# A change to a kernel

A Trainium2 kernel in raw Bass. Each change is traced through the code before it is run; then its result is given, and at the end why.

## The inputs

From the reference program:

~~~python
kernel_name = 'mk_gnn_preln_d1_gnn_r32_d9c630'
~~~

The reference program's inputs, by name, type and shape:

~~~text
x: float32 [500, 256]
src: int32 [16500]
dst: int32 [16500]
edge_attr_128: float32 [16500, 128]
edge_weight: float32 [16500]
L0_gnn_w1: float32 [256, 64]
L0_gnn_b1: float32 [64]
L0_gnn_kw1: float32 [128, 32]
L0_gnn_kb1: float32 [32]
L0_gnn_kw2: float32 [32, 4160]
L0_gnn_kb2: float32 [4160]
L0_gnn_w2: float32 [64, 256]
L0_gnn_b2: float32 [256]
L0_gnn_g_in: float32 [256]
L0_gnn_be_in: float32 [256]
L0_gnn_m_in: float32 [256]
L0_gnn_v_in: float32 [256]
L0_gnn_g_msg: float32 [64]
L0_gnn_be_msg: float32 [64]
L0_gnn_m_msg: float32 [64]
L0_gnn_v_msg: float32 [64]
L0_gnn_g_upd: float32 [64]
L0_gnn_be_upd: float32 [64]
L0_gnn_m_upd: float32 [64]
L0_gnn_v_upd: float32 [64]
L0_gnn_g_out: float32 [256]
L0_gnn_be_out: float32 [256]
L0_gnn_m_out: float32 [256]
L0_gnn_v_out: float32 [256]
~~~

## The kernel

This version passes the check below. Parts that the changes do not touch are left out, as marked.

~~~python
import concourse.bass as bass
from concourse import mybir
from contextlib import ExitStack
N, D, E, H, KH, DE = 500, 256, 16500, 64, 32, 128
P = 128
TILES = -(-E // P)
QT = 4
HT = QT // 2
GQ = 4
GT = QT * GQ
GROUPS = TILES // GT
assert TILES == GROUPS * GT + 1
FQUADS = GROUPS * GQ
QUADS = FQUADS + 1
PAIRS = 2 * FQUADS + 1
HALVES = 4
WIN = 2 * HALVES
C1 = KH + 1
RW = HALVES * C1
TW = RW + WIN
ODD_B, MAIN, EVEN_B = 0, 2, C1 + 2
CA = EVEN_B + 2
AW = N // 2 + HALVES - 1
NC, NP = 4, N // 4
SETTLED = 5
UPD_PART = 3
UPDATES = 6
SWEEPS = -(-N // WIN)
LEAD = 3
SPEC = 2
BEFORE = LEAD + 1
EDGE_STEPS = BEFORE + GROUPS - LEAD
SLOTS = LEAD + 1
FULL_NP = 112
AM_SPLIT = CA // 2
K_EVEN, K_ODD, K_BLOCKS = C1, C1 + 1, C1 + 2
K_PARTS = (0, 9, 18, 27, K_BLOCKS)
UPD_STEPS = 1 + (C1 + 1) // 2
WARM_FRONT = 28
K_LOADS = 16 * (len(K_PARTS) - 1)
YQ_BEFORE = LEAD * GQ + 1
SRC_PARTS = (GQ, GQ, 2 * GQ, 2 * GQ, 2 * GQ)
SRC_BEHIND = (LEAD, LEAD + 2, LEAD + 3)
assert sum(SRC_PARTS) == FQUADS
BN_EPS = LN_EPS = 1e-5
MID = (WIN - 1) / 2
SETS = 6
IN, MSG, UPD, OUT = slice(0, 2), 2, 3, slice(4, 6)
COLS = 5 * SETS + 1
PARAMS = 2 * H + KH + COLS + TILES + P + NC + H
def gnn_kernel(nc, x, src_row, src_first, src_dst, params, ea_t, kmat, w2t, out):
    fp32, bf16, i16, i32, u32 = (mybir.dt.float32, mybir.dt.bfloat16, mybir.dt.int16, mybir.dt.int32,
                                 mybir.dt.uint32)
    ALU = mybir.AluOpType
    ACT = mybir.ActivationFunctionType
    AX = mybir.AxisListType
    ds = bass.ds
    table = nc.dram_tensor("m_table", (2 * N, P), fp32).ap()
    with ExitStack() as ctx:
        def sb(name, shape, dt=fp32):
            return ctx.enter_context(nc.sbuf_tensor(name, shape, dt))
        def pb(name, shape, dt=fp32):
            return ctx.enter_context(nc.psum_tensor(name, shape, dt))
        def sem(name):
            return ctx.enter_context(nc.semaphore(name))
# ... lines 66 to 78 left out
            (last - P - NC - TILES, last - P - NC),
            (last - P - NC, last - NC),
            (last - NC, last),
            (last, PARAMS)))
        kb1c = colp[:, COLS - 1:COLS]
        kbd = sb("kbd", [P, K_BLOCKS, H])
        w2t_s = sb("w2t_s", [P, 2, P])
        var = sb("var", [P, SETS])
        sd = sb("sd", [P, SETS])
        rs = sb("rs", [P, SETS])
        nt = sb("nt", [P, SETS])
        scl = sb("scl", [P, SETS])
        bia = sb("bia", [P, SETS])
        w2e = sb("w2e", [P, D])
        shift = sb("shift", [P, D])
        diag = sb("diag", [P, 2, 2, P])
        ones_wide = sb("ones_wide", [P, P])
        yr = sb("yr", [P, 2, QT * P])
        zero = sb("zero", [P, 1])
        st = sb("st", [NP, NC, 6])
        mv = sb("mv", [NP, NC, 2])
        lv = sb("lv", [NP, NC])
        lsd = sb("lsd", [NP, NC])
        lrs = sb("lrs", [NP, NC])
        lnt = sb("lnt", [NP, NC])
        lnb = sb("lnb", [NP, NC])
        h = sb("h", [NP, NC, D])
        lit = sb("lit", [P, 2, N])
        mt = sb("mt", [P, N // 2])
        m3 = sb("m3", [NP, NC, 3, H], bf16)
        mrem = sb("mrem", [NP, NC, H])
        mrem2 = sb("mrem2", [NP, NC, H])
        mtab = sb("mtab", [NP, NC, 2, P])
        nid = sb("nid", [P, NC, HT * P], i16)
        odd = sb("odd", [P, 2, TILES], i32)
        par_i, tpar_i = odd[:, 0, :], odd[:, 1, :]
        par = sb("par", [P, TILES, 2])
        gidx = sb("gidx", [P, TILES], i32)
        base = sb("base", [P, TILES])
        half_f = sb("half_f", [1, TILES - 1 + GT])
        half_i = sb("half_i", [1, TILES - 1 + GT], i32)
        rel = sb("rel", [P, TILES])
        base_i = sb("base_i", [P, TILES], i32)
        rel_i = sb("rel_i", [P, TILES], i32)
        off = rel
        worst = sb("worst", [P, 1])
        bad = sb("bad", [P, 1])
        back_in = sb("back_in", [P, TILES - SETTLED * GT])
        late = sb("late", [P, 1])
        ones = sb("ones", [P, 1])
        root_of_one = sb("root_of_one", [P, 1])
        flag = sb("flag", [1, 1], i32)
        wsel = sb("wsel", [P, TILES, 2, HALVES])
        wa = sb("wa", [P, TILES, HALVES])
        rsb = sb("rsb", [P, TILES, KH])
        rq = sb("rq", [P, GQ, QT, H])
        ohx = sb("ohx", [NP, SPEC, NC, HT * P], bf16)
        oh = sb("oh", [NP, GQ, NC, HT * P], bf16)
        sg = sb("sg", [P, GQ, HT, P])
        sm = sb("sm", [P, 2, HT, 2, H])
        rhs = sb("rhs", [P, 2, QT, C1, HALVES])
        am = sb("am", [P, CA, AW])
        idle = sb("idle", [P, 512], bf16)
        updt = lit[:, 0, 0:N // 2]
        usum = lit[:, 1, :].rearrange("p (c b n) -> p c b n", c=2, b=2)
        outs = h[:].rearrange("p (c b) d -> p c b d", b=2)
        pf = pb("pf", [P, 2, 512])
        pr = pb("pr", [P, 2, 512])
        pa = pb("pa", [P, 4, 512])
        ld = {k: sem("ld_" + k) for k in ("x", "first", "src0", "src1", "src2", "src3", "src4", "ends", "k", "w2", "prm",
                                          "ea_last")}
        ea_pre = [sem(f"ea_pre{i}") for i in range(2 * LEAD)]
        ea_in = [sem(f"ea_in{i}") for i in range(GROUPS - LEAD)]
        gathered = [sem(f"gathered{i}") for i in range(GQ)]
        dv = sem("dv")
        win_step = sem("win_step")
        cleared = sem("cleared")
        ones_ready = sem("ones_ready")
        idle_ready = sem("idle_ready")
        stats_ready = sem("stats_ready")
        roots_ready = sem("roots_ready")
        scales_ready = sem("scales_ready")
        h_ready = sem("h_ready")
        h_last_ready = sem("h_last_ready")
        hT_ready = sem("hT_ready")
        li_ready = sem("li_ready")
        z_ready = sem("z_ready")
        mt_ready = sem("mt_ready")
        mT_ready = sem("mT_ready")
        m3_ready = sem("m3_ready")
        mT_again = sem("mT_again")
        mtab_ready = sem("mtab_ready")
        table_sent = sem("table_sent")
        ids_ready = sem("ids_ready")
        bad_ready = sem("bad_ready")
        nid_ready = sem("nid_ready")
        flag_ready = sem("flag_ready")
        odd_ready = sem("odd_ready")
        index_step = sem("index_step")
        places_ready = sem("places_ready")
        gather_may_start = sem("gather_may_start")
        y_made = sem("y_made")
        y_rectified = sem("y_rectified")
        y_turned = sem("y_turned")
        edge_taken = sem("edge_taken")
        r_ready = sem("r_ready")
        onehot_ready = sem("onehot_ready")
        extra_ready = sem("extra_ready")
        front_done = sem("front_done")
        sm_ready = sem("sm_ready")
        rhs_ready = sem("rhs_ready")
        back_done = sem("back_done")
        added = sem("added")
        sweep_done = sem("sweep_done")
        first_half_made = sem("first_half_made")
        u_done = sem("u_done")
        halves_copied = sem("halves_copied")
        halves_summed = sem("halves_summed")
        updt_ready = sem("updt_ready")
        diag_ready = sem("diag_ready")
        shift_ready = sem("shift_ready")
        xb_ready = sem("xb_ready")
        w2e_ready = sem("w2e_ready")
        out_mm = sem("out_mm")
        out_ready = sem("out_ready")
        out_sent = sem("out_sent")
        block = ctx.enter_context(nc.Block())
        def y_bank(number):
            return pa[:, 2, :] if number == 1 else pr[:, 0, :]
        def out_bank(rows):
            return pf[0:NP, 1 - rows, rows * D:(rows + 1) * D] if rows < 2 else pa[0:NP, rows, 0:D]
        def load_flag(eng):
            eng.wait_ge(flag_ready, 1)
            return eng.value_load(flag[0:1, 0:1], min_val=0, max_val=P)
# ... lines 213 to 232 left out
        def _(sp):
# ... lines 234 to 236 left out
            def load_src(part):
                cols = slice(sum(SRC_PARTS[:part]) * HT * P, sum(SRC_PARTS[:part + 1]) * HT * P)
                sp.dma_start(srcb[:, cols], src_row[:, cols].to_broadcast([P, SRC_PARTS[part] * HT * P])
                             ).then_inc(ld[f"src{part}"], 16)
# ... lines 241 to 252 left out
            for g in range(LEAD + 1, GROUPS):
                sp.wait_ge(y_made, YQ_BEFORE + (g - LEAD) * GQ)
                sp.dma_start(ea[:, g % SLOTS, :], ea_t[:, g * GT * P:(g + 1) * GT * P]).then_inc(ea_in[g - LEAD], 16)
                blocks = slice(K_PARTS[g - SLOTS], K_PARTS[g - SLOTS + 1])
                sp.dma_start(kbd[:, blocks, :], kmat[:, blocks, :]).then_inc(ld["k"], 16)
                if g in SRC_BEHIND:
                    load_src(2 + SRC_BEHIND.index(g))
# ... lines 260 to 264 left out
        def _(pool):
            nc.gpsimd.memset(am[:, 0:AM_SPLIT, :], 0.0).then_inc(cleared, 1)
            def step(ins):
                done[0] += 1
                ins.then_inc(index_step, 1)
                pool.wait_ge(index_step, done[0])
            done = [0]
            pool.wait_ge(ld["ends"], 16)
            pool.wait_ge(odd_ready, 1)
            step(nc.gpsimd.tensor_tensor(base_i[:], tile_i, tpar_i, ALU.subtract))
            step(nc.gpsimd.tensor_tensor(rel_i[:], dste, base_i[:], ALU.subtract))
            nc.gpsimd.tensor_copy(rel[:], rel_i[:]).then_inc(places_ready, 1)
            step(nc.gpsimd.tensor_copy(base[:], base_i[:]))
            step(nc.gpsimd.tensor_copy(par[:, :, 1], par_i))
            nc.gpsimd.tensor_scalar(par[:, :, 0], par[:, :, 1], -1.0, 1.0, ALU.mult, ALU.add)
            step(nc.gpsimd.tensor_scalar(gidx[:], srce, 2.0, None, ALU.mult))
            step(nc.gpsimd.tensor_tensor(gidx[:], gidx[:], par_i, ALU.add))
            nc.gpsimd.tensor_scalar(half_f[:, 0:SETTLED * GT], base[0:1, 0:SETTLED * GT], 0.5, None, ALU.mult)
            step(nc.gpsimd.tensor_scalar(half_f[:, SETTLED * GT:TILES], base[0:1, SETTLED * GT:], 0.5, float(NP),
                                         ALU.mult, ALU.max))
            nc.gpsimd.tensor_copy(half_i[:], half_f[:]).then_inc(ids_ready, 1)
# ... lines 286 to 308 left out
        def _(act):
# ... lines 310 to 313 left out
            nc.scalar.copy(am[:, AM_SPLIT:, :], zero[:].unsqueeze(2).to_broadcast([P, CA - AM_SPLIT, AW])
                           ).then_inc(cleared, 1)
            def rectify(number, quads, buf, bank, parts=P, width=QT * P):
                act.wait_ge(y_made, quads)
                nc.scalar.activation(buf[0:parts, 0:width], bank[0:parts, 0:width], ACT.Relu,
                                     bias=kb1c[0:parts]).then_inc(y_rectified, 1)
            def store_r(t0, number, tiles=GT):
                act.wait_ge(y_turned, number + 1)
                if tiles == GT:
                    nc.scalar.copy(rsb[:, ds(t0, GT), :].rearrange("p (j i) c -> p i j c", i=QT),
                                   pr[:, 1, :].rearrange("p (i j c) -> p i j c", i=QT, j=GQ)).then_inc(edge_taken, 1)
                else:
                    nc.scalar.copy(rsb[:, t0, :], pr[:, 1, 0:KH]).then_inc(edge_taken, 1)
# ... lines 327 to 331 left out
            def node_numbers(pair):
                at = slice(2 * pair, 2 * pair + 2)
                nc.scalar.copy(nid[:, at, :], pcols[:, at].unsqueeze(2).to_broadcast([P, 2, HT * P])).then_inc(nid_ready, 1)
# ... lines 335 to 345 left out
            act.wait_ge(z_ready, 1)
            nc.scalar.activation(mt[:], pa[:, 0, 0:N // 2], ACT.Relu, scale=scl[:, MSG:MSG + 1],
                                 bias=bia[:, MSG:MSG + 1]).then_inc(mt_ready, 1)
            rectify(0, GQ, yr[:, 0], y_bank(0))
            act.wait_ge(mT_again, 1)
            mp = pa[0:NP, 3, 0:NC * H].rearrange("p (c k) -> p c k", k=H)
            for b in range(2):
                ins = nc.scalar.copy(mtab[:, :, b, b * H:(b + 1) * H], mp)
# ... lines 354 to 359 left out
            def sweep(s):
                f0, p0, t0 = s * FQUADS, s * PAIRS, s * TILES
                first_sweep = isinstance(s, int)
                def take_r(tile, qi, slot, tiles=QT, first=False):
                    if not first:
                        act.wait_ge(back_done, p0 + 2 * (qi - 3))
                    nc.scalar.copy(rq[:, slot, 0:tiles, 0:KH], rsb[:, ds(tile, tiles), :]).then_inc(r_ready, 1)
                def place_messages(qi, tile, pq, first=False):
                    act.wait_ge(front_done, f0 + (qi + 1))
# ... lines 369 to 397 left out
                            store_r((LEAD - 1) * GT, LEAD - 1)
                        if early and q == 1:
                            store_r(TILES - 1, LEAD, 1)
                        if edge and q == 2:
                            act.wait_ge(y_turned, g - 1 + BEFORE)
                            rectify(g - 1 + BEFORE, g * GQ + YQ_BEFORE, yr[:, 1], y_bank(0))
                        if edge and q == GQ - 1:
                            store_r(g * GT + (LEAD - 1) * GT, g - 1 + BEFORE)
                act.wait_ge(edge_taken, 1 if first_sweep else EDGE_STEPS)
                for q in range(2):
                    take_r(q * QT, q, q, first=True)
                place_messages(0, HT, 0, first=True)
                if first_sweep:
                    for a in range(2):
                        for j, v in enumerate((scl, bia)):
                            ins = nc.scalar.activation(diag[:, j, a, :], ident, ACT.Copy, scale=v[:, 4 + a:5 + a])
                    ins.then_inc(diag_ready, 1)
                    rectify(2, 3 * GQ, yr[:, 0], y_bank(2))
                    store_r(GT, 1)
                group(0, first=True, early=first_sweep)
                if first_sweep:
                    with act.Fori(1, GROUPS - LEAD + 1) as g:
                        group(g, edge=True)
                    with act.Fori(GROUPS - LEAD + 1, GROUPS - 1) as g:
                        group(g)
                else:
                    with act.Fori(1, GROUPS - 1) as g:
                        group(g)
                group(GROUPS - 1, last=True)
            act.wait_ge(ids_ready, 1)
            sweep(0)
            missed = load_flag(act)
            def ending():
                for c in range(2):
                    act.wait_ge(u_done, c + 1)
                    nc.scalar.copy(usum[:, c], pr[:, :, c * P:c * P + NP]).then_inc(halves_copied, 1)
                    act.wait_ge(halves_summed, c + 1)
                    nc.scalar.activation(updt[:, c * NP:(c + 1) * NP], pf[:, c, 0:NP], ACT.Relu,
                                         scale=scl[:, UPD:UPD + 1], bias=bia[:, UPD:UPD + 1]).then_inc(updt_ready, 1)
                for c in range(2):
                    act.wait_ge(out_ready, 2 * c + 2)
                    act.dma_start(out_rows_of[rest, c], outs[rest, c]).then_inc(out_sent, 16)
            finish(act, missed, sweep, ending)
        @block.vector
        def _(dve):
            done = [0]
            def step(ins):
                done[0] += 1
                ins.then_inc(dv, 1)
                dve.wait_ge(dv, done[0])
            def inverse_root(r, s, v, t):
                step(nc.vector.reciprocal(r, s))
                step(nc.vector.scalar_tensor_tensor(out=t, in0=r, scalar=-0.5, in1=r, op0=ALU.mult, op1=ALU.mult))
                step(nc.vector.tensor_tensor(t, t, v, ALU.mult))
                step(nc.vector.scalar_tensor_tensor(out=r, in0=t, scalar=1.5, in1=r, op0=ALU.add, op1=ALU.mult))
            nc.vector.memset(idle[:], 0.0).then_inc(idle_ready, 1)
            nc.vector.memset(zero[:], 0.0)
            nc.vector.memset(ones[:], 1.0).then_inc(ones_ready, 1)
            nc.vector.memset(ones_wide[:], 1.0)
            nc.vector.memset(mtab[:], 0.0)
            nc.vector.memset(half_f[:], 0.0)
            step(nc.vector.memset(rq[:], 0.0))
            nc.vector.memset(rq[:, :, :, KH:C1], 1.0)
            dve.wait_ge(ld["x"], 32)
            for c in range(NC):
                ins = nc.vector.bn_stats(st[:, c, :], xs[:, c // 2, c % 2, :])
            step(ins)
            for c in range(NC):
                ins = nc.vector.bn_aggr(mv[:, c, :], st[:, c, :])
            step(ins)
            nc.vector.tensor_scalar_add(lv[:], mv[:, :, 1], LN_EPS).then_inc(stats_ready, 1)
            dve.wait_ge(ld["prm"], 16)
            nc.vector.tensor_scalar_add(var[:], colp[:, 3 * SETS:4 * SETS], BN_EPS).then_inc(stats_ready, 1)
            dve.wait_ge(ld["ends"], 16)
            nc.vector.tensor_single_scalar(odd[:], ends[:, 1:3, :], 1, op=ALU.bitwise_and).then_inc(odd_ready, 1)
            dve.wait_ge(roots_ready, 1)
            dve.wait_ge(stats_ready, 2)
            inverse_root(lrs[:], lsd[:], lv[:], lnt[:])
            nc.vector.scalar_tensor_tensor(out=lnb[:], in0=mv[:, :, 0], scalar=-1.0, in1=lrs[:], op0=ALU.mult,
                                           op1=ALU.mult).then_inc(scales_ready, 1)
            dve.wait_ge(scales_ready, 1)
            end = NC - 1
            step(nc.vector.tensor_scalar(h[:, end, :], xs[:, end // 2, end % 2, :], lrs[:, end:NC], lnb[:, end:NC],
                                         ALU.mult, ALU.add))
            nc.vector.tensor_scalar_max(h[:, end, :], h[:, end, :], 0.0).then_inc(h_last_ready, 1)
            dve.wait_ge(roots_ready, 2)
            inverse_root(rs[:], sd[:], var[:], nt[:])
            step(nc.vector.tensor_tensor(scl[:], colp[:, 0:SETS], rs[:], ALU.mult))
            step(nc.vector.tensor_tensor(nt[:], colp[:, 2 * SETS:3 * SETS], colp[:, 4 * SETS:5 * SETS], ALU.subtract))
            step(nc.vector.tensor_tensor(nt[:], nt[:], scl[:], ALU.mult))
            nc.vector.tensor_tensor(bia[:], colp[:, SETS:2 * SETS], nt[:], ALU.subtract).then_inc(scales_ready, 1)
            def slot_weights():
                for a in range(HALVES):
                    for b in range(2):
                        ins = nc.vector.scalar_tensor_tensor(out=wsel[:, :, b, a], in0=rel[:],
                                                             scalar=float(2 * a + b), in1=we[:],
                                                             op0=ALU.is_equal, op1=ALU.mult)
                return ins
            def half_weights():
                return nc.vector.tensor_tensor(wa[:], wsel[:, :, 0, :], wsel[:, :, 1, :], ALU.add)
            def make_m3():
                dve.wait_ge(mT_ready, 1)
                mp = pa[0:NP, 1, 0:NC * H].rearrange("p (c k) -> p c k", k=H)
                nc.vector.tensor_copy(m3[:, :, 0, :], mp).then_inc(m3_ready, 1)
                dve.wait_ge(m3_ready, 1)
                step(nc.vector.tensor_tensor(mrem[:], mp, m3[:, :, 0, :], ALU.subtract))
                nc.vector.tensor_copy(m3[:, :, 1, :], mrem[:]).then_inc(m3_ready, 1)
                dve.wait_ge(m3_ready, 2)
                step(nc.vector.tensor_tensor(mrem2[:], mrem[:], m3[:, :, 1, :], ALU.subtract))
                nc.vector.tensor_copy(m3[:, :, 2, :], mrem2[:]).then_inc(m3_ready, 1)
            def mark_far():
                step(nc.vector.tensor_scalar_add(off[:], rel[:], -MID))
                step(nc.vector.tensor_tensor(off[:], off[:], off[:], ALU.mult))
                step(nc.vector.reduce_max(worst[:], off[:], AX.X))
            def mark_misses():
                nc.vector.tensor_scalar(back_in[:], base[:, SETTLED * GT:], float(2 * NP), None, ALU.is_lt)
                step(nc.vector.tensor_scalar(bad[:], worst[:], MID * MID + 0.5, None, ALU.is_gt))
                step(nc.vector.reduce_max(late[:], back_in[:], AX.X))
                nc.vector.tensor_tensor(bad[:], bad[:], late[:], ALU.max).then_inc(bad_ready, 1)
            regs = [dve.alloc_register(f"half{t}") for t in range(GT + 1)]
            def sweep(s):
                f0, q0, p0, a0 = s * FQUADS, s * QUADS, s * PAIRS, s * TILES
                first_sweep = isinstance(s, int)
                def one_hot(qi, slot, chunks=range(NC), first=False):
                    if chunks[0] == 0 and not first:
                        dve.wait_ge(front_done, f0 + (qi - 3))
                    n, at = len(chunks), slice(chunks[0], chunks[-1] + 1)
                    ins = nc.vector.tensor_tensor(
                        oh[:, slot, at, :],
                        srcb[0:NP, ds(qi * (HT * P), HT * P)].unsqueeze(1).to_broadcast([NP, n, HT * P]),
                        nid[0:NP, at, :], ALU.is_equal)
                    if chunks[-1] == NC - 1:
                        ins.then_inc(onehot_ready, 1)
                def outer(t0, qi, q, h, tiles=HT, first=False):
                    if h == 0:
                        dve.wait_ge(r_ready, q0 + (qi + 1))
                    if not first:
                        dve.wait_ge(back_done, p0 + 2 * (qi - 2) + (h + 1))
                    at = slice(h * HT, h * HT + tiles)
                    nc.vector.tensor_tensor(
                        rhs[:, q % 2, at], rq[:, q % GQ, at, 0:C1].unsqueeze(3).to_broadcast([P, tiles, C1, HALVES]),
                        wa[:, ds(t0 + h * HT, tiles), :].unsqueeze(2).to_broadcast([P, tiles, C1, HALVES]),
                        ALU.mult).then_inc(rhs_ready, 1)
                def load_places(t0):
                    dve.reg_load(regs[:], half_i[0:1, ds(t0, GT + 1)])
                def places(first, tiles=QT):
                    return [dve.snap(r, min_val=0, max_val=AW - HALVES) for r in regs[first:first + tiles]]
                def add(place, qi, q, t, first=False):
                    if t % HT == 0:
                        dve.wait_ge(back_done, p0 + 2 * qi + (t // HT + 1))
                    if not (first and t == 0 and first_sweep):
                        dve.wait_ge(added, a0 + QT * qi + t)
                    blocks = slice(ODD_B, EVEN_B) if t % 2 else slice(MAIN, CA)
                    win = am[:, blocks, ds(place, HALVES)]
                    got = pa[:, 2 * (q % 2) + t // HT, t % HT * TW:(t % HT + 1) * TW]
                    nc.vector.tensor_tensor(win, win, got.rearrange("p (c a) -> p c a", a=HALVES),
                                            ALU.add).then_inc(added, 1)
# ... lines 555 to 571 left out
                def extra_one_hot(q):
                    nc.vector.tensor_tensor(
                        ohx[:, q], srcx[0:NP, q * HT * P:(q + 1) * HT * P].unsqueeze(1).to_broadcast([NP, NC, HT * P]),
                        nid[0:NP], ALU.is_equal).then_inc(extra_ready, 1)
                def add_shift(c):
                    dve.wait_ge(shift_ready, 1)
                    nc.vector.tensor_tensor(xs[:, c], xs[:, c], shift[0:NP].unsqueeze(1).to_broadcast([NP, 2, D]), ALU.add
                                            ).then_inc(xb_ready, 1)
                def first_outers(q):
                    for h in range(2):
                        outer(q * QT, q, q, h, first=True)
                if first_sweep:
                    dve.wait_ge(places_ready, 1)
                    step(slot_weights())
                    dve.wait_ge(nid_ready, 2)
                    dve.wait_ge(ld["first"], 16)
# ... lines 588 to 590 left out
                    make_m3()
                    step(half_weights())
                    one_hot(1, 1, first=True)
                    extra_one_hot(1)
# ... lines 595 to 620 left out
                dve.wait_ge(added, a0 + TILES)
            sweep(0)
            dve.sem_inc(sweep_done, 1)
            missed = load_flag(dve)
            def ending():
                dve.wait_ge(xb_ready, 2)
                for c in range(NC):
                    dve.wait_ge(out_mm, c + 1)
                    nc.vector.tensor_tensor(outs[:, c // 2, c % 2, :], xs[:, c // 2, c % 2, :],
                                            out_bank(c), ALU.add).then_inc(out_ready, 1)
            with dve.If(missed < 1):
                ending()
            with dve.Else():
                dve.wait_ge(first_half_made, 1)
                nc.vector.memset(am[:], 0.0)
                nc.vector.memset(base[:], float(-WIN))
                nc.vector.memset(half_f[:], float(-HALVES)).then_inc(win_step, 1)
                with dve.Fori(1, SWEEPS + 1) as s:
                    dve.wait_ge(sweep_done, s)
                    dve.wait_ge(win_step, s * 4 - 3)
                    nc.vector.tensor_scalar_add(half_f[:], half_f[:], float(HALVES))
                    nc.vector.tensor_scalar_add(base[:], base[:], float(WIN)).then_inc(win_step, 1)
                    dve.wait_ge(win_step, s * 4 - 2)
                    nc.vector.tensor_copy(half_i[:], half_f[:])
                    nc.vector.tensor_tensor(rel[:], dste, base[:], ALU.subtract).then_inc(win_step, 1)
                    dve.wait_ge(win_step, s * 4 - 1)
                    slot_weights().then_inc(win_step, 1)
                    dve.wait_ge(win_step, s * 4)
                    half_weights().then_inc(win_step, 1)
                    dve.wait_ge(win_step, s * 4 + 1)
                    sweep(s)
                    dve.sem_inc(sweep_done, 1)
                ending()
            dve.end_ifs()
        @block.tensor
        def _(pe):
            def edge_quad(j, ea_quad, bank, width=QT * P):
                nc.tensor.matmul(bank[j * KH:(j + 1) * KH, 0:width], kw1s, ea_quad, start=True, stop=True,
                                 tile_position=(0, j * KH)).then_inc(y_made, 1)
            def turn(number, buf, parts=P, tiles=QT):
                pe.wait_ge(y_rectified, number + 1)
                if not isinstance(number, int) or number > 0:
                    pe.wait_ge(edge_taken, number)
                for i in range(tiles):
                    ins = nc.tensor.transpose(pr[:, 1, i * P:i * P + parts], buf[0:parts, i * P:(i + 1) * P],
                                              ident[0:parts, 0:parts])
                ins.then_inc(y_turned, 1)
            def early_quads(g, quads):
                for j in quads:
                    if j % 2 == 0:
                        pe.wait_ge(ea_pre[2 * g + j // 2], 16)
                    edge_quad(j, ea[:, g, j * QT * P:(j + 1) * QT * P], y_bank(g))
            def keep_busy(times, bank):
                for i in range(times):
                    nc.tensor.matmul(bank, idle[:, 0:P], idle[:], start=True, stop=True)
            pe.wait_ge(idle_ready, 1)
            keep_busy(WARM_FRONT, pa[:, 3, :])
            pe.wait_ge(ld["prm"], 16)
            for i, c in enumerate((0, 1, NC - 1, 2)):
                if c == NC - 1:
                    pe.wait_ge(h_last_ready, 1)
                else:
                    pe.wait_ge(h_ready, c + 1)
                at = (c % 2 * 2 + c // 2) * NP
                for a in range(2):
                    ins = nc.tensor.transpose(pf[:, a, at:at + NP], h[:, c, a * P:(a + 1) * P],
                                              ident[0:NP, 0:NP])
            ins.then_inc(hT_ready, 1)
            for a in range(2):
                pe.wait_ge(li_ready, a + 1)
                for b in range(2):
                    ins = nc.tensor.matmul(pa[b * H:(b + 1) * H, 0, 0:N // 2], w1s[:, a * H:(a + 1) * H],
                                           lit[:, a, b * (N // 2):(b + 1) * (N // 2)], start=a == 0, stop=a == 1,
                                           tile_position=(0, b * H))
            ins.then_inc(z_ready, 1)
            early_quads(0, range(GQ))
            def turn_m(bank):
                for i in range(2):
                    ins = nc.tensor.transpose(bank[0:NP, i * P:(i + 1) * P], mt[:, i * NP:(i + 1) * NP], ident)
                return ins
            pe.wait_ge(mt_ready, 1)
            turn_m(pa[:, 1, :]).then_inc(mT_ready, 1)
            turn_m(pa[:, 3, :]).then_inc(mT_again, 1)
            early_quads(1, range(GQ))
            turn(0, yr[:, 0])
            def out_layer_scale():
                pe.wait_ge(diag_ready, 1)
                pe.wait_ge(ld["w2"], 16)
                for a in range(2):
                    nc.tensor.matmul(pf[:, SPEC % 2, D + a * P:D + (a + 1) * P], w2t_s[:, a, :], diag[:, 0, a, :],
                                     start=True, stop=True)
            def out_layer_shift():
                for a in range(2):
                    nc.tensor.matmul(pf[:, (SPEC + 1) % 2, D + a * P:D + (a + 1) * P], ones_wide[:], diag[:, 1, a, :],
                                     start=True, stop=True)
            def count_misses():
                pe.wait_ge(bad_ready, 1)
                nc.tensor.matmul(pf[0:1, SPEC % 2, D - 1:D], bad[:], ones[:], start=True, stop=True)
            def update(half, steps):
                nodes = slice(half * NP, (half + 1) * NP)
                into = slice(half * P, half * P + NP)
                for i in steps:
                    if i == 0:
                        for b in range(2):
                            for j, (k0, at) in enumerate(((K_EVEN, EVEN_B), (K_ODD, ODD_B))):
                                ins = nc.tensor.matmul(pr[j * H:(j + 1) * H, b, into], kbd[:, k0, :], am[:, at + b, nodes],
                                                       start=True, stop=False, tile_position=(0, j * H))
                    else:
                        for j in range(2):
                            c = 2 * (i - 1) + j
                            if c < C1:
                                for b in range(2):
                                    rows = slice(b * H, (b + 1) * H)
                                    ins = nc.tensor.matmul(pr[j * H:(j + 1) * H, b, into], kbd[rows, c, :],
                                                           am[rows, MAIN + c, nodes], start=False, stop=c >= C1 - 2,
                                                           tile_position=(b * H, j * H))
                return ins
            def sweep(s):
                f0, q0, p0 = s * FQUADS, s * QUADS, s * PAIRS
                first_sweep = isinstance(s, int)
                def front(qi, slot, first=False):
                    pe.wait_ge(onehot_ready, f0 + (qi + 1))
                    if not first:
                        pe.wait_ge(sm_ready, f0 + (qi - 1))
                    pq = slot % 2
                    spec = first_sweep and isinstance(qi, int) and qi < SPEC
                    if spec:
                        pe.wait_ge(extra_ready, qi + 1)
                    if first_sweep and isinstance(qi, int) and qi == SPEC + 2:
                        pe.wait_ge(w2e_ready, 1)
                        count_misses()
                    if first_sweep and isinstance(qi, int) and qi == SPEC + 3:
                        pe.wait_ge(shift_ready, 1)
                    if first_sweep and isinstance(qi, int) and qi == SPEC + 4:
                        pe.wait_ge(flag_ready, 1)
                    if first_sweep and isinstance(qi, int) and qi == SPEC:
                        out_layer_scale()
                    if first_sweep and isinstance(qi, int) and qi == SPEC + 1:
                        out_layer_shift()
                    for part in range(3):
                        if first_sweep and first:
                            pe.wait_ge(m3_ready, part + 1)
                    for t in range(QT if spec else HT):
                        made = oh[:, slot] if t < HT else ohx[:, qi]
                        for c in range(NC):
                            for part in range(3):
                                ins = nc.tensor.matmul(pf[:, pq, t * H:(t + 1) * H],
                                                       made[:, c, t % HT * P:(t % HT + 1) * P], m3[:, c, part, :],
                                                       start=c == 0 and part == 0, stop=c == NC - 1 and part == 2)
                    ins.then_inc(front_done, 1)
                def back(g, qi, q, tiles=QT, first=False):
                    pq, slot = q % 2, q % GQ
                    for h in range(-(-tiles // HT)):
                        n = min(tiles, HT)
                        if h == 0:
                            visits = (g + 1) * (16 * HT) if tiles == QT else GROUPS * 16 * HT + 16
                            visits -= 16 * HT if slot < SPEC else 0
                            if first_sweep and qi < SPEC:
                                pe.wait_ge(sm_ready, qi + 1)
                            else:
                                pe.wait_ge(gathered[slot], s * (GROUPS * 16 * HT + 16 * (slot == 0)) + visits)
                            pe.wait_ge(r_ready, q0 + (qi + 1))
                        else:
                            pe.wait_ge(sm_ready, f0 + (qi + 1))
                        pe.wait_ge(rhs_ready, p0 + 2 * qi + (h + 1))
                        if not first:
                            pe.wait_ge(added, s * TILES + QT * (qi - 2) + (h + 1) * HT)
                        bank = pa[:, 2 * pq + h, :]
                        for i in range(n):
                            messages = sg[:, slot, i, :] if h == 0 else sm[:, pq, i].rearrange("p b k -> p (b k)")
                            at = i * (RW + 2 * WIN)
                            nc.tensor.matmul(bank[:, at:at + RW], messages,
                                             rhs[:, pq, h * HT + i].rearrange("p c a -> p (c a)"),
                                             start=True, stop=True)
                        nc.tensor.matmul(bank[:, RW:RW + n * WIN],
                                         rq[:, slot, h * HT:(h + 1) * HT, :].rearrange("p t c -> p (t c)"),
                                         wsel[:, ds(g * GT + (q * QT + h * HT), n), :, :]
                                         .rearrange("p t b a -> p (t b a)"),
                                         start=True, stop=True).then_inc(back_done, 1)
                def group(g, first=False, last=False, edge=False, updates=False, early=False):
                    for q in range(GQ):
                        qi = g * GQ + q
                        if not (last and q == GQ - 1):
                            front(qi + 1, (q + 1) % GQ, first=first and q == 0)
                        if early and q == 0:
                            pe.wait_ge(y_rectified, LEAD)
                            pe.wait_ge(ld["ea_last"], 16)
                            edge_quad(0, ea_last[:], y_bank(LEAD), P)
                            turn(LEAD - 1, yr[:, (LEAD - 1) % 2])
                        if early and q == 1:
                            turn(LEAD, yr[:, 1], KH, 1)
                        if edge and q == 1:
                            pe.wait_ge(y_rectified, g - 1 + BEFORE)
                            pe.wait_ge(ea_in[g - 1], 16)
                            for j in range(GQ):
                                edge_quad(j, ea[:, (g - 1 + LEAD) % SLOTS, j * QT * P:(j + 1) * QT * P], y_bank(0))
                        if edge and q == GQ - 1:
                            turn(g - 1 + BEFORE, yr[:, 1])
                        back(g, qi, q, first=first and q < 2)
                        part = (g - SETTLED - 1) * GQ + q if updates else -1
                        part = -1 if part >= UPDATES else part
                        if part == 0:
                            pe.wait_ge(added, SETTLED * GT)
                            pe.wait_ge(edge_taken, EDGE_STEPS)
                            pe.wait_ge(ld["k"], K_LOADS)
                        if part >= 0:
                            ins = update(0, range(part * UPD_PART, (part + 1) * UPD_PART))
                            if part == UPDATES - 1:
                                ins.then_inc(first_half_made, 1)
                if first_sweep:
                    pe.wait_ge(y_rectified, 1)
                    early_quads(2, range(GQ))
                front(0, 0, first=True)
                if first_sweep:
                    turn(1, yr[:, 1])
                group(0, first=True, early=first_sweep)
                if first_sweep:
                    for g in range(1, SETTLED):
                        group(g, edge=True)
                    for g in range(SETTLED, GROUPS):
                        group(g, last=g == GROUPS - 1, edge=g <= GROUPS - LEAD, updates=True)
                else:
                    with pe.Fori(1, GROUPS - 1) as g:
                        group(g)
                    group(GROUPS - 1, last=True)
                back(GROUPS - 1, FQUADS, GQ, 1)
            def redo_first_half():
                update(0, range(UPD_STEPS)).then_inc(first_half_made, 1)
                pe.wait_ge(first_half_made, 2)
            def out_rows(c):
                pe.wait_ge(updt_ready, c + 1)
                for b in range(2):
                    nc.tensor.matmul(out_bank(2 * c + b), updt[b * H:(b + 1) * H, c * NP:(c + 1) * NP],
                                     w2e[b * H:(b + 1) * H, :], start=True, stop=True).then_inc(out_mm, 1)
            def sum_halves(c):
                pe.wait_ge(halves_copied, c + 1)
                if c:
                    pe.wait_ge(out_ready, 2)
                for b in range(2):
                    ins = nc.tensor.matmul(pf[b * H:(b + 1) * H, c, 0:NP], pair_sum, usum[:, c, b, :],
                                           start=True, stop=True, tile_position=(0, b * H))
                ins.then_inc(halves_summed, 1)
            def ending():
                pe.wait_ge(first_half_made, 1)
                pe.sem_inc(u_done, 1)
                sum_halves(0)
                out_rows(0)
                pe.wait_ge(sweep_done, 1)
                update(1, range(UPD_STEPS)).then_inc(u_done, 1)
                sum_halves(1)
                out_rows(1)
            sweep(0)
            missed = load_flag(pe)
            finish(pe, missed, sweep, ending, redo_first_half)
def kernel(x, src, dst, edge_attr_128, edge_weight, **params):
    import numpy as np
    import concourse.bacc as bacc
    from concourse import mybir as mb
    from concourse.bass_utils import run_bass_kernel_spmd
    low = lambda v: np.ascontiguousarray(v).view(np.int16)[::v.itemsize // 2]
    p = {k[len("L0_gnn_"):]: np.asarray(v) for k, v in params.items()}
    src, dst, w = np.asarray(src), np.asarray(dst), np.asarray(edge_weight)
    pad = TILES * P - E
    src = np.concatenate([src, np.zeros(pad, src.dtype)])
    dst = np.concatenate([dst, np.repeat(dst[-1:], pad)])
    w = np.concatenate([w, np.zeros(pad, w.dtype)])
    kern = np.concatenate([p["kw2"], p["kb2"][None]]).reshape(C1, H + 1, H)
    twice = lambda v: np.concatenate([v, v])
    none = np.zeros(P, np.float32)
    cols = [c for k in ("g", "be", "m", "v") for c in
            (p[k + "_in"][:P], p[k + "_in"][P:], twice(p[k + "_msg"]), twice(p[k + "_upd"]),
             p[k + "_out"][:P], p[k + "_out"][P:])]
    cols += [none, none, twice(p["b1"]), none, p["b2"][:P], p["b2"][P:], np.tile(p["kb1"], GQ)]
    kmat = np.zeros((P, K_BLOCKS, H), kern.dtype)
    for b in range(2):
        kmat[b * H:(b + 1) * H, 0:C1] = kern[:, 1:, :].transpose(2, 0, 1)
    kmat[0:C1, K_EVEN] = kern[:, 0, :]
    kmat[H:H + C1, K_ODD] = kern[:, 0, :]
    w2t = p["w2"].T.reshape(2, P, H).transpose(1, 0, 2)
    arrays = {
        "x": np.asarray(x),
        "src_row": low(src)[:FQUADS * QT * P].reshape(FQUADS, 2, HT * P)[:, 1].reshape(1, -1),
        "src_first": low(src)[:SPEC * QT * P].reshape(SPEC, 2, HT * P)[:, 0].reshape(1, -1),
        "src_dst": np.stack([src.reshape(TILES, P).T, dst.reshape(TILES, P).T,
                             np.broadcast_to(dst[None, ::P], (P, TILES))], axis=1),
        "params": np.concatenate([p["w1"].reshape(2, P, H).transpose(1, 0, 2).reshape(P, 2 * H), p["kw1"],
                                  np.stack(cols, axis=1), w.reshape(TILES, P).T, np.eye(P, dtype=np.float32),
                                  np.stack([2 * np.arange(P) + 2 * NP * (c // 2) + c % 2 for c in range(NC)], axis=1)
                                  .astype(np.float32),
                                  np.tile(np.eye(H, dtype=np.float32), (2, 1))], axis=1),
        "ea_t": np.concatenate([np.asarray(edge_attr_128), np.zeros((pad, DE), np.float32)]).T,
        "kmat": kmat, "w2t": np.concatenate([w2t, w2t], axis=2).reshape(P, 2 * P),
    }
    arrays = {"in_" + k: np.ascontiguousarray(v) for k, v in arrays.items()}
    nc = bacc.Bacc("TRN2", target_bir_lowering=False, num_devices=1)
    args = [nc.dram_tensor(k, v.shape, mb.dt.from_np(v.dtype), kind="ExternalInput").ap() for k, v in arrays.items()]
    args.append(nc.dram_tensor("out_x", (N, D), mb.dt.float32, kind="ExternalOutput").ap())
    gnn_kernel(nc, *args)
    r = run_bass_kernel_spmd(nc, [arrays], core_ids=[0])
    return r.results[0]["out_x"]
~~~

## The check

Each version is built for the chip and then run in the instruction-level simulator with its race detector on. The run must end, and the outputs must be finite and agree with the reference within bounds. A version can fail by a data race, a semaphore race, a deadlock, NaN or inf, wrong values, a read of memory that it has not written, or a refusal by the build. The simulator fills memory that was never written with NaN and refuses most reads of bytes that still belong to an earlier tile.

## Change 1, to the kernel above

~~~diff
--- before.py
+++ after.py
@@ -131,7 +131,7 @@
         wsel = sb("wsel", [P, TILES, 2, HALVES])
         wa = sb("wa", [P, TILES, HALVES])
         rsb = sb("rsb", [P, TILES, KH])
-        rq = sb("rq", [P, GQ, QT, H])
+        rq = sb("rq", [P, GQ, QT, C1])
         ohx = sb("ohx", [NP, SPEC, NC, HT * P], bf16)
         oh = sb("oh", [NP, GQ, NC, HT * P], bf16)
         sg = sb("sg", [P, GQ, HT, P])
@@ -153,6 +153,7 @@
         dv = sem("dv")
         win_step = sem("win_step")
         cleared = sem("cleared")
+        unused_clear = sem("unused_clear")
         ones_ready = sem("ones_ready")
         idle_ready = sem("idle_ready")
         stats_ready = sem("stats_ready")
@@ -450,13 +451,13 @@
                 step(nc.vector.scalar_tensor_tensor(out=t, in0=r, scalar=-0.5, in1=r, op0=ALU.mult, op1=ALU.mult))
                 step(nc.vector.tensor_tensor(t, t, v, ALU.mult))
                 step(nc.vector.scalar_tensor_tensor(out=r, in0=t, scalar=1.5, in1=r, op0=ALU.add, op1=ALU.mult))
+            nc.vector.memset(pa[H:P, :, RW:RW + 2 * WIN], 0.0).then_inc(unused_clear, 1)
             nc.vector.memset(idle[:], 0.0).then_inc(idle_ready, 1)
             nc.vector.memset(zero[:], 0.0)
             nc.vector.memset(ones[:], 1.0).then_inc(ones_ready, 1)
             nc.vector.memset(ones_wide[:], 1.0)
             nc.vector.memset(mtab[:], 0.0)
             nc.vector.memset(half_f[:], 0.0)
-            step(nc.vector.memset(rq[:], 0.0))
             nc.vector.memset(rq[:, :, :, KH:C1], 1.0)
             dve.wait_ge(ld["x"], 32)
             for c in range(NC):
@@ -673,6 +674,7 @@
             def keep_busy(times, bank):
                 for i in range(times):
                     nc.tensor.matmul(bank, idle[:, 0:P], idle[:], start=True, stop=True)
+            pe.wait_ge(unused_clear, 1)
             pe.wait_ge(idle_ready, 1)
             keep_busy(WARM_FRONT, pa[:, 3, :])
             pe.wait_ge(ld["prm"], 16)
@@ -792,7 +794,7 @@
                             nc.tensor.matmul(bank[:, at:at + RW], messages,
                                              rhs[:, pq, h * HT + i].rearrange("p c a -> p (c a)"),
                                              start=True, stop=True)
-                        nc.tensor.matmul(bank[:, RW:RW + n * WIN],
+                        nc.tensor.matmul(bank[0:HT * C1, RW:RW + n * WIN],
                                          rq[:, slot, h * HT:(h + 1) * HT, :].rearrange("p t c -> p (t c)"),
                                          wsel[:, ds(g * GT + (q * QT + h * HT), n), :, :]
                                          .rearrange("p t b a -> p (t b a)"),
@@ -895,7 +897,7 @@
     for b in range(2):
         kmat[b * H:(b + 1) * H, 0:C1] = kern[:, 1:, :].transpose(2, 0, 1)
     kmat[0:C1, K_EVEN] = kern[:, 0, :]
-    kmat[H:H + C1, K_ODD] = kern[:, 0, :]
+    kmat[C1:2 * C1, K_ODD] = kern[:, 0, :]
     w2t = p["w2"].T.reshape(2, P, H).transpose(1, 0, 2)
     arrays = {
         "x": np.asarray(x),
~~~

### Trace

1. Hunks in order.
- `rq` goes from [P, 4, 4, 64] to [P, 4, 4, 33].
- New semaphore `unused_clear`.
- DVE gains a first instruction, a memset of `pa[64:128, :, 132:148]` to 0 in all four `pa` banks, incrementing `unused_clear`.
- `step(memset(rq, 0))` goes; the ones memset of `rq[..., 32:33]` stays.
- PE waits `unused_clear >= 1` first.
- The `rq` matmul in `back` writes `bank[0:66, ...]` instead of all 128 rows.
- `kmat` K_ODD rows move from 64..96 to 33..65.

2. Shapes of the `rq` matmul. `rq[:, slot, h*2:(h+1)*2, :]` flattened as `(t c)` has step 33, count 2, so it merges into 66 columns. Output rows are `HT * C1` = 66, starting at partition 0. The moving operand has n*8 = 16 columns, or 8 for the last tile. Output columns are 132..147, inside one bank. Legal, and M matches.

3. Does K_ODD meet the right rows? Rows 0..32 hold tile 0's `rq`, rows 33..65 tile 1's. For t=1, `got` is columns 140..279: 140..147 are tile 1's `wsel` columns and land in blocks 0..1 (ODD_B), and 148..279 are messages. K_ODD now has weights at rows 33..65, tile 1's rows. For t=0, `got` is 0..139; 132..139 land in EVEN_B, and K_EVEN weights rows 0..32. The cross products (rows 33..65 in EVEN_B, 0..32 in ODD_B) meet zero weights. Both sides moved together.

4. What is in rows 66..127 of columns 132..147 when `add` reads all 128 partitions? The `rq` matmul no longer writes them; message matmuls cover 0..131 and 148..279. Per bank:
- Bank 0: z is written to rows 0..127, columns 0..249, finite.
- Bank 1: `turn_m` writes rows 0..124, columns 0..255; rows 125..127 keep the new memset's 0.
- Bank 2: `y_bank(1)`, four quads of 32 rows and 512 columns, finite.
- Bank 3: `keep_busy` writes zeros everywhere, then `turn_m` writes rows 0..124.
So every byte is written and finite. Zero is not kept, since z, m and y values remain there. Does that harm? They add into `am` rows 66..127 of the four bias blocks at most once per tile, 129 adds, so they stay finite. `update` step 0 multiplies them by `kbd` rows 66..127 of K_EVEN/K_ODD, which `np.zeros` leaves at 0. Product 0. Other update steps read only `MAIN + c`.

5. Does `start=True` on later matmuls destroy the retained bytes? The Trainium skill's PSUM page says that only bits are cleared and unwritten bytes keep their data, readable by VectorE. The page's warning is about accumulating onto stale bits, but all `back` matmuls use start=True and never accumulate.

6. Is the new memset ordered? PE's first instruction is `wait_ge(unused_clear, 1)`, before `keep_busy` touches `pa[:, 3, :]`. ACT's printed `pa` reads follow PE semaphores such as `z_ready`. One increment, one waiting value, never cleared. VectorE may write fp32 to PSUM; start partition 64 with 64 partitions, pattern [4, 16], is plain. No collision can occur while PE waits.

7. Are the retained bytes ordered against the DVE read? PE wrote them, or for rows 125..127 of bank 1 waited for the memset that did, before its `back` matmuls, which increment `back_done`; the skill states that MATMULs complete in program order. `add` waits `back_done >= 2*qi + t//2 + 1`. For qi=0, t=0 that is 1. The next overwrite of a bank waits for `added`: qi=2, h=0 waits 2, qi=3, h=1 waits 8. Unchanged.

8. `rq` contents. Columns 0..31 come from `take_r`, column 32 from the ones memset, so all 33 are covered. Slots 0..3 get four tiles each on qi 0..3. For the last quad (qi=64, slot 0, one tile), the matmul still reads tiles 0..1; tile 1 keeps qi=60's finite data, in rows 33..65 of EVEN_B, weighted 0. `outer` reads `0:C1`, the full width. A use of the old width in the left-out ACT lines cannot be judged.

9. Removed `step`. `done[0]` is a running count raised together with `dv`, so printed DVE waits shift together. The zero-to-ones overwrite it guarded is gone. The ones reach PE through `rhs_ready`, incremented much later on DVE, after `step(bn_stats)` and others. `mtab` and `half_f` memsets also precede those steps, and `odd_ready` and `scales_ready` come later still.

10. Redo path. `am` is memset whole, and `pa` rows 66..127 keep the same finite values through further sweeps; `out_bank` writes of `pa` come only in `ending`. Space: `rq` shrinks, and one semaphore on roughly ninety stays below the 256 on the core, of which some are reserved.

11. Forecast: no fault found. The riskiest new access is `add` reading rows 66..127 of columns 132..147; early matmuls plus the new memset make it written and finite, and zero rows in `kmat` remove it from the result. The expected outcome is a pass.

Verdict before the run: it passes the check (chance of passing: 88 in 100).

### Result

The version passed the check. It also gave the right result on a Trainium2 chip.

## Why change 1 passed

A near version failed with a data race:

~~~text
PsumBankConflict: PSUM bank conflict (core 0): PE WRITE(pa) and the earlier DVE WRITE(pa) both use PSUM bank 7, partitions 64-95, and nothing orders them: the earlier instruction is DVE instruction #8 and engine PE is only synchronized with DVE instructions through #1.
Prior Instruction I-1443 : DVE Memset out=[dt.float32@pa_set+131204:[[2048, 64], [512, 4], [1, 16]]] mode=Const constant=0  update:S[unused_clear]++1
[cut]
~~~

From that version to this one:

~~~diff
--- before.py
+++ after.py
@@ -452,4 +452,5 @@
                 step(nc.vector.tensor_tensor(t, t, v, ALU.mult))
                 step(nc.vector.scalar_tensor_tensor(out=r, in0=t, scalar=1.5, in1=r, op0=ALU.add, op1=ALU.mult))
+            nc.vector.memset(pa[H:P, :, RW:RW + 2 * WIN], 0.0).then_inc(unused_clear, 1)
             nc.vector.memset(idle[:], 0.0).then_inc(idle_ready, 1)
             nc.vector.memset(zero[:], 0.0)
@@ -459,5 +460,4 @@
             nc.vector.memset(half_f[:], 0.0)
             nc.vector.memset(rq[:, :, :, KH:C1], 1.0)
-            nc.vector.memset(pa[H:P, :, RW:RW + 2 * WIN], 0.0).then_inc(unused_clear, 1)
             dve.wait_ge(ld["x"], 32)
             for c in range(NC):
@@ -675,4 +675,5 @@
                 for i in range(times):
                     nc.tensor.matmul(bank, idle[:, 0:P], idle[:], start=True, stop=True)
+            pe.wait_ge(unused_clear, 1)
             pe.wait_ge(idle_ready, 1)
             keep_busy(WARM_FRONT, pa[:, 3, :])
~~~

The easiest place to break is the new memset's order against PE. It writes `pa[H:P, :, RW:RW + 2 * WIN]`, so it touches all four `pa` banks, and PE's first matmuls, `keep_busy(WARM_FRONT, pa[:, 3, :])`, write all of `pa[:, 3, :]`.

Here the memset is the first DVE instruction and PE begins with `pe.wait_ge(unused_clear, 1)`.

The near version issued the memset after the ones memset of `rq` and gave PE no such wait. Its PE waited only for `idle_ready`, the increment of DVE instruction #1, while the memset was #8. The message names exactly that: a PE write and the DVE Memset in bank 7, partitions 64-95, with PE "only synchronized with DVE instructions through #1". The PE instruction is cut; it is likely a `keep_busy` matmul. The message gives the rule, and the PSUM page of the Trainium skill agrees: different engines must be ordered by bank and quadrant.

The values hold too. Rows 66 to 127 of the window columns are written before `add` reads them: by the memset, z, `turn_m`, y or idle matmuls. `np.zeros` leaves the `K_EVEN` and `K_ODD` weights there at 0. `kmat[C1:2 * C1, K_ODD]` matches the packed rows 33 to 65.

The trace in hindsight. The forecast was right. Step 6 decided it, with steps 3 and 4 for the values.

Step 8 is false in "the last quad (qi=64": `FQUADS` is 8 * 4 = 32, so the last quad is qi=32. It is also false in "tile 1 keeps qi=60's finite data": slot 0 was last filled whole at qi=28. Its conclusion stands, since that data falls on zero weights.

Step 10's "roughly ninety" semaphores is 80 by the printed declarations; still under the 256 on the core, of which some are reserved.

Step 8 left the unseen ACT lines open; the passing run settles that doubt for the inputs tested. Step 10's redo path partly rests on left-out `finish` code, and whether the run took it is not shown.

To carry over. When a PSUM memset is added on VectorE, find TensorE's first write to each bank and quadrant it touches, warm-up matmuls included, and check for a wait before it that covers that memset, such as one on the memset's own increment. When a matmul's output rows shrink, check who wrote the remaining rows that are still read and whether their weights are zero.
